# A change to a kernel

A Trainium2 kernel in Tile for eight cores. Each change is traced through the code before it is run; then its result is given, and at the end why.

## The inputs

From the reference program:

~~~python
kernel_name = 'mk_sandwich_d2_jaxref_r8_e1bb50'
~~~

The reference program's inputs, by name, type and shape, before any split over the cores:

~~~text
L0_attn_data: bfloat16 [2, 1024, 128]
L0_attn_W_qkv: bfloat16 [128, 3072]
L0_attn_b_qkv: bfloat16 [3072]
L0_attn_W_out: bfloat16 [1024, 128]
L0_attn_b_out: bfloat16 [128]
L0_ffn_enc_W: bfloat16 [128, 256]
L0_ffn_enc_b: bfloat16 [256]
L0_ffn_s2c_W: bfloat16 [256, 64]
L0_ffn_s2c_b: bfloat16 [64]
L0_ffn_rW1: bfloat16 [64, 64]
L0_ffn_rb1: bfloat16 [64]
L0_ffn_rW2: bfloat16 [64, 8]
L0_ffn_rb2: bfloat16 [8]
L0_ffn_We1: bfloat16 [8, 64, 128]
L0_ffn_be1: bfloat16 [8, 128]
L0_ffn_We2: bfloat16 [8, 128, 64]
L0_ffn_be2: bfloat16 [8, 64]
L0_ffn_c2s_W: bfloat16 [64, 256]
L0_ffn_c2s_b: bfloat16 [256]
L0_ffn_dec_W: bfloat16 [256, 128]
L0_ffn_dec_b: bfloat16 [128]
L0_ffn_ln_g: bfloat16 [128]
L0_ffn_ln_b: bfloat16 [128]
L1_attn_w_qkv: bfloat16 [384, 128]
L1_attn_b_qkv: bfloat16 [384]
L1_attn_w_o: bfloat16 [128, 128]
L1_attn_b_o: bfloat16 [128]
L1_ffn_Wr: bfloat16 [128, 8]
L1_ffn_W1: bfloat16 [8, 128, 512]
L1_ffn_b1: bfloat16 [8, 512]
L1_ffn_W2: bfloat16 [8, 512, 128]
L1_ffn_b2: bfloat16 [8, 128]
~~~

## The kernel

This version passes the check below.

~~~python
import numpy as np
import ml_dtypes
import concourse.bass as bass
import concourse.tile as tile
from concourse import mybir
F32 = mybir.dt.float32
BF = mybir.dt.bfloat16
HF = mybir.dt.float16
I32 = mybir.dt.int32
U32 = mybir.dt.uint32
AF = mybir.ActivationFunctionType
ALU = mybir.AluOpType
AX = mybir.AxisListType
PSUM = bass.MemoryType.PSUM
def input_shard_spec():
    return {"L0_attn_data": ("core_a", None, None)}
SAFE = 60.0
def kernel(tc, ins, outs):
    nc = tc.nc
    out = outs[0]
    x = ins["L0_attn_data"]
    eye = np.eye(128, dtype=np.float32)
    hm = (np.arange(128)[:, None] % 8 == np.arange(128)[None, :] % 8).astype(np.float32)
    c_ident = nc.inline_tensor(eye.astype(np.float16), name="own_ident")
    blk = (np.arange(128)[:, None] // 32 == np.arange(4)[None, :]).astype(np.float32)
    c_misc = nc.inline_tensor(np.concatenate([eye, hm, blk], axis=1).astype(ml_dtypes.bfloat16), name="own_misc")
    with (
        tc.tile_pool(name="wp", bufs=1) as wp,
        tc.tile_pool(name="wk", bufs=2) as wk,
        tc.tile_pool(name="sm", bufs=4) as sm,
    ):
        def row1(ap):
            return ap.rearrange("(a n) -> a n", a=1)
        xk = wp.tile([128, 8, 128], BF, name="xk")
        xs = x[0].rearrange("(p b) d -> p b d", p=128)
        for hh, eng in ((0, nc.sync), (1, nc.scalar)):
            eng.dma_start(out=xk[:, hh * 4:hh * 4 + 4, :], in_=xs[:, hh * 4:hh * 4 + 4, :])
        pid = nc.partition_id()
        grp = pid // 4
        qi = pid % 4
        wqkv = wp.tile([128, 3, 256], BF, name="wqkv")
        nc.sync.dma_start(
            out=wqkv[:],
            in_=ins["L0_attn_W_qkv"][:, :].rearrange("d (s c) -> d s c", s=3)[:, :, bass.ds(qi * 256, 256)],
        )
        ident = wp.tile([128, 128], HF, name="ident")
        nc.sync.dma_start(out=ident[:], in_=c_ident[:, :])
        bq = ins["L0_attn_b_qkv"]
        bcolb = wp.tile([128, 2], BF, name="bcolb")
        nc.sync.dma_start(out=bcolb[:], in_=bq[0:1024].rearrange("(n w) -> w n", w=128)[:, bass.ds(qi * 2, 2)])
        bvb = wp.tile([128, 4, 64], BF, name="bvb")
        nc.sync.dma_start(
            out=bvb[:].rearrange("p h d -> p (h d)"), in_=row1(bq[2048:3072])[:, bass.ds(qi * 256, 256)].to_broadcast([128, 256]),
        )
        dum = wp.tile([1, 4], F32, name="dum")
        ones = wp.tile([1, 256], BF, name="ones")
        nc.gpsimd.memset(ones[:], 1.0)
        wrm = wp.tile([128, 512], HF, name="wrm")
        nc.gpsimd.memset(wrm[:], 0.0)
        vA = wp.tile([128, 8, 4, 65], HF, name="vA")
        nc.gpsimd.memset(vA[:, :, :, 64:65], 1.0)
        nc.scalar.activation(dum[0:1, 0:1], ones[0:1, 0:1], AF.Exp)
        mhalf = wp.tile([128, 4], F32, name="mhalf")
        nc.gpsimd.memset(mhalf[:], -0.5)
        wout = wp.tile([128, 2, 128], BF, name="wout")
        wo_all = ins["L0_attn_W_out"][:, :].rearrange("(j p) d -> p j d", p=128)
        nc.sync.dma_start(out=wout[:], in_=wo_all[:, bass.ds(qi * 2, 2), :])
        misc = wp.tile([128, 260], BF, name="misc")
        nc.sync.dma_start(out=misc[:], in_=c_misc[:, :])
        identb = misc[:, 0:128]
        hmask = misc[:, 128:256]
        blk32 = misc[:, 256:260]
        xo = wp.tile([128, 2, 128], BF, name="xo")
        nc.sync.dma_start(
            out=xo[:],
            in_=x[0].rearrange("(p q b) d -> p q b d", p=128, q=4)[:, bass.ds(qi, 1), :, :],
        )
        rows = wp.tile([1, 2048], BF, name="rows")
        ro = {}
        o = 0
        def addrow(key, ap, n):
            nonlocal o
            ro[key] = (o, n)
            nc.sync.dma_start(out=rows[0:1, o:o + n], in_=ap)
            o += n
        def R(key, i=0, w=None):
            a, n = ro[key]
            w = n if w is None else w
            return rows[0:1, a + i * w:a + i * w + w]
        addrow("b_out", row1(ins["L0_attn_b_out"][:]), 128)
        addrow("enc_b", row1(ins["L0_ffn_enc_b"][:]), 256)
        addrow("s2c_b", row1(ins["L0_ffn_s2c_b"][:]), 64)
        addrow("be2", ins["L0_ffn_be2"][:, :].rearrange("(a e) m -> a (e m)", a=1), 512)
        addrow("c2s_b", row1(ins["L0_ffn_c2s_b"][:]), 256)
        addrow("dec_b", row1(ins["L0_ffn_dec_b"][:]), 128)
        addrow("b1qkv", row1(ins["L1_attn_b_qkv"][:]), 384)
        addrow("b_o", row1(ins["L1_attn_b_o"][:]), 128)
        b2 = wp.tile([128, 128], BF, name="b2")
        g32 = wp.tile([128, 2, 32], HF, name="g32")
        encw = wp.tile([128, 256], BF, name="encw")
        s2cw = wp.tile([128, 2, 64], BF, name="s2cw")
        rw1 = wp.tile([128, 64], BF, name="rw1")
        rw2 = wp.tile([65, 8], BF, name="rw2")
        we1 = wp.tile([128, 8, 128], BF, name="we1")
        we2 = wp.tile([128, 8, 64], BF, name="we2")
        c2sw = wp.tile([128, 256], BF, name="c2sw")
        decw = wp.tile([128, 2, 128], BF, name="decw")
        lng = wp.tile([128, 2, 128], BF, name="lng")
        wqkv1 = wp.tile([128, 3, 128], BF, name="wqkv1")
        wo1 = wp.tile([128, 128], BF, name="wo1")
        wr = wp.tile([128, 8], BF, name="wr")
        w1 = wp.tile([128, 8, 512], HF, name="w1")
        w1a = wp.tile([128, 8, 512], BF, name="w1a")
        w1b = wp.tile([128, 8, 512], BF, name="w1b")
        w2 = wp.tile([128, 8, 4, 128], BF, name="w2")
        send = wp.tile([128, 8, 258], HF, name="send")
        recv = wp.tile([128, 8, 258], HF, name="recv")
        wall = wp.tile([128, 3072], BF, name="wall")
        woall = wp.tile([64, 16, 128], BF, name="woall")
        ball = wp.tile([1, 3072], BF, name="ball")
        def late_loads():
            q = nc.sync
            for t in (rw1, we1):
                nc.gpsimd.memset(t[64:128], 0.0)
            q.dma_start(out=wall[:], in_=ins["L0_attn_W_qkv"][:, :])
            q.dma_start(out=woall[:], in_=ins["L0_attn_W_out"][:, :].rearrange("(h p) d -> p h d", p=64))
            q.dma_start(out=ball[:], in_=row1(bq[:]))
            q.dma_start(out=encw[:], in_=ins["L0_ffn_enc_W"][:, :])
            q.dma_start(out=s2cw[:], in_=ins["L0_ffn_s2c_W"][:, :].rearrange("(j p) d -> p j d", p=128))
            q.dma_start(out=rw1[0:64, :], in_=ins["L0_ffn_rW1"][:, :])
            q.dma_start(out=rw1[64:65, :], in_=row1(ins["L0_ffn_rb1"][:]))
            q.dma_start(out=rw2[0:64, :], in_=ins["L0_ffn_rW2"][:, :])
            q.dma_start(out=rw2[64:65, :], in_=row1(ins["L0_ffn_rb2"][:]))
            q.dma_start(out=we1[0:64, :, :], in_=ins["L0_ffn_We1"][:, :, :].rearrange("e m h -> m e h"))
            q.dma_start(out=we1[64:65, :, :].rearrange("a e h -> a (e h)"), in_=ins["L0_ffn_be1"][:, :].rearrange("(a e) h -> a (e h)", a=1))
            q.dma_start(out=we2[:], in_=ins["L0_ffn_We2"][:, :, :].rearrange("e h m -> h e m"))
            for a in range(2):
                q.dma_start(out=c2sw[a * 64:(a + 1) * 64, :], in_=ins["L0_ffn_c2s_W"][:, :])
            q.dma_start(out=decw[:], in_=ins["L0_ffn_dec_W"][:, :].rearrange("(j p) d -> p j d", p=128))
            for i, k in enumerate(("L0_ffn_ln_g", "L0_ffn_ln_b")):
                q.dma_start(out=lng[:, i, :], in_=row1(ins[k][:]).to_broadcast([128, 128]))
            q.dma_start(out=wqkv1[:], in_=ins["L1_attn_w_qkv"][:, :].rearrange("(j p) d -> p j d", p=128))
            q.dma_start(out=wo1[:], in_=ins["L1_attn_w_o"][:, :])
            q.dma_start(out=wr[:], in_=ins["L1_ffn_Wr"][:, :])
            W1 = ins["L1_ffn_W1"]
            q.dma_start(out=w1a[1:128, :, :], in_=W1[:, 1:128, :].rearrange("e d h -> d e h"))
            q.dma_start(out=w1a[0:1, :, :].rearrange("a e h -> a (e h)"), in_=ins["L1_ffn_b1"][:, :].rearrange("(a e) h -> a (e h)", a=1))
            nc.gpsimd.memset(ct[64:128, :], 0.0)
            nc.gpsimd.memset(ct[64:65, :], 1.0)
            nc.gpsimd.memset(rt[64:65, :], 1.0)
            nc.gpsimd.memset(g32[:], 0.0)
            nc.gpsimd.memset(b2[:], 0.0)
            for k in range(4):
                q.dma_start(out=b2[k * 32:k * 32 + 8, :], in_=ins["L1_ffn_b2"][:, :])
            nc.gpsimd.memset(w1b[0:1, :, :], 0.0)
            q.dma_start(out=w1b[1:128, :, :], in_=W1[:, 0:1, :].rearrange("e a h -> a e h").to_broadcast([127, 8, 512]))
            for e in range(8):
                nc.gpsimd.tensor_tensor(w1[:, e, :], w1a[:, e, :], w1b[:, e, :], ALU.subtract)
            q.dma_start(out=w2[:], in_=ins["L1_ffn_W2"][:, :, :].rearrange("e (n p) d -> p e n d", p=128))
        ct = wp.tile([128, 256], HF, name="ct")
        rt = wp.tile([65, 256], HF, name="rt")
        iota = wp.tile([128, 8], U32, name="iota")
        nc.gpsimd.iota(iota[:], [[1, 8]], base=0, channel_multiplier=0)
        def moments(src, n, tag):
            st = sm.tile([128, n, 6], F32, name="st_" + tag)
            mv = sm.tile([128, n, 2], F32, name="mv_" + tag)
            for b in range(n):
                nc.vector.bn_stats(st[:, b, :], src(b))
            for b in range(n):
                nc.vector.bn_aggr(mv[:, b, :], st[:, b, :])
            return mv
        def rsqrt(var, n, tag):
            rs = sm.tile([128, n], F32, name="rs_" + tag)
            v = sm.tile([128, n], F32, name="v_" + tag)
            nc.vector.tensor_scalar(v[:], var, 1e-5, None, ALU.add)
            nc.gpsimd.tensor_tensor(rs[:], v[:], mhalf[:, 0:n], ALU.pow)
            return rs
        def stats(src, n, tag):
            mv = moments(src, n, tag)
            return mv, rsqrt(mv[:, :, 1], n, tag)
        def norm(dst, src, mv, rs, b):
            nc.vector.tensor_scalar(dst, src, mv[:, b, 0:1], rs[:, b:b + 1], ALU.subtract, ALU.mult)
        ET = mybir.EngineType
        order = tc.manual_schedule(engines={ET.PE, ET.Activation, ET.DVE, ET.Pool})
        order.__enter__()
        pool_y = tc.tile_pool(name="psY", bufs=1, space=PSUM)
        psY = pool_y.__enter__()
        with (
            tc.tile_pool(name="psS", bufs=2, space=PSUM) as psS,
            tc.tile_pool(name="psO", bufs=1, space=PSUM) as psO,
            tc.tile_pool(name="psP", bufs=2, space=PSUM) as psP,
            tc.tile_pool(name="pp", bufs=3) as pp,
        ):
            def keep_warm(n):
                t = psP.tile([128, 512], F32, name="warm0", tag="p")
                for i in range(n):
                    nc.tensor.matmul(t[:], wrm[:, 0:128], wrm[:])
            xnT = wp.tile([128, 1024], HF, name="xnT")
            keep_warm(9)
            st01 = [stats(lambda b: xk[:, g * 4 + b, :], 4, "a%d" % g) for g in range(2)]
            bcol = wp.tile([128, 2], F32, name="bcol")
            nc.gpsimd.tensor_copy(bcol[:], bcolb[:])
            nc.gpsimd.memset(send[:], 0.0)
            qT = wp.tile([128, 4, 2, 256], HF, name="qT")
            kT = wp.tile([128, 2, 1024], HF, name="kT")
            def proj_k(j, g, eng):
                k_ps = psP.tile([128, 512], F32, name="k_ps", tag="p")
                nc.tensor.matmul(k_ps[:], wqkv[:, 1, j * 128:(j + 1) * 128], xnT[:, g * 512:(g + 1) * 512])
                if eng == 0:
                    nc.scalar.copy(kT[:, j, g * 512:(g + 1) * 512], k_ps[:])
                else:
                    nc.vector.tensor_copy(kT[:, j, g * 512:(g + 1) * 512], k_ps[:])
            xns, tps = [], []
            for g in range(2):
                mv, rs = st01[g]
                xn = wp.tile([128, 4, 128], HF, name="xn%d" % g)
                nmr = sm.tile([128, 1], F32, name="nmr%d" % g)
                nc.vector.scalar_tensor_tensor(nmr[:], mv[:, 3, 0:1], -1.0, rs[:, 3:4], ALU.mult, ALU.mult)
                for b in range(3):
                    norm(xn[:, b, :], xk[:, g * 4 + b, :], mv, rs, b)
                nc.scalar.activation(xn[:, 3, :], xk[:, g * 4 + 3, :], AF.Identity, bias=nmr[:], scale=rs[:, 3:4])
                tp = psP.tile([128, 512], HF, name="tp", tag="p")
                for b in (0, 1, 3, 2):
                    if g == 1 and b == 3:
                        proj_k(0, 0, 0)
                    nc.tensor.transpose(tp[:, b * 128:(b + 1) * 128], xn[:, b, :], ident[:])
                if g == 0:
                    keep_warm(4)
                    nc.scalar.copy(xnT[:, 0:512], tp[:])
                else:
                    nc.vector.tensor_copy(xnT[:, 512:1024], tp[:])
            def chunk(c):
                return (qi + (1 + c)) % 4 if c < 3 else qi
            def proj_q(c, j):
                q_ps = psP.tile([128, 256], F32, name="q_ps", tag="p")
                nc.tensor.matmul(q_ps[:], wqkv[:, 0, j * 128:(j + 1) * 128], xnT[:, bass.ds(chunk(c) * 256, 256)])
                nc.vector.tensor_scalar(qT[:, c, j, :], q_ps[:], bcol[:, j:j + 1], None, ALU.add)
            def proj_v(k2):
                ps, tag = ((psY, "yps"), (psO, "ops"), (psP, "p"), (psP, "p"))[k2]
                v_ps = ps.tile([128, 2, 4, 64], F32, name="v_ps", tag=tag)
                for k in range(2):
                    kb = k2 * 2 + k
                    nc.tensor.matmul(v_ps[:, k, :, :], xnT[:, kb * 128:(kb + 1) * 128], wqkv[:, 2, :])
                nc.vector.tensor_tensor(
                    vA[:, k2 * 2:k2 * 2 + 2, :, 0:64], v_ps[:], bvb[:].unsqueeze(1).to_broadcast([128, 2, 4, 64]), ALU.add,
                )
            S, P, O, Y, ON, OT = {}, {}, {}, {}, {}, {}
            def emit_S(g, dummies=0):
                u, cc = divmod(g, 4)
                c, j = divmod(u, 2)
                t = S[g] = psS.tile([128, 2, 2, 256], F32, name="S")
                for i in range(dummies):
                    nc.tensor.matmul(t[:, 0, :, :].rearrange("p k q -> p (k q)"), wrm[:, 0:128], wrm[:])
                for k in range(2):
                    kb = cc * 2 + k
                    for h in range(2):
                        nc.tensor.matmul(
                            t[:, h, k, :],
                            kT[h * 64:(h + 1) * 64, j, kb * 128:(kb + 1) * 128],
                            qT[h * 64:(h + 1) * 64, c, j, :],
                        )
            def emit_exp(g):
                u, cc = divmod(g, 4)
                if cc == 0:
                    P[u] = pp.tile([128, 2, 8, 256], BF, name="P")
                nc.scalar.activation(P[u][:, :, cc * 2:cc * 2 + 2, :], S.pop(g)[:], AF.Exp, scale=0.125)
            def emit_AV(g):
                u, cc = divmod(g, 4)
                c, j = divmod(u, 2)
                if cc == 0:
                    O[u] = psO.tile([128, 4, 65], F32, name="ops", tag="ops")
                for k in range(2):
                    kb = cc * 2 + k
                    for h in range(2):
                        for qb in range(2):
                            nc.tensor.matmul(
                                O[u][:, qb * 2 + h, :],
                                P[u][:, h, kb, qb * 128:(qb + 1) * 128],
                                vA[:, kb, j * 2 + h, :],
                                start=(kb == 0 and h == 0 and qb == 0), stop=(kb == 7), skip_group_check=True,
                            )
            def post1(u):
                ops = O.pop(u)
                ri = sm.tile([128, 4], F32, name="ri")
                nc.vector.reciprocal(ri[:], ops[:, :, 64])
                on = ON[u] = wk.tile([128, 4, 64], HF, name="on")
                nc.vector.tensor_tensor(on[:], ops[:, :, 0:64], ri[:].unsqueeze(2).to_broadcast([128, 4, 64]), ALU.mult)
            def post2(u, ps=None, tag="p"):
                on = ON.pop(u)
                tp = (ps or psP).tile([128, 256], HF, name="otp", tag=tag)
                for qb in range(2):
                    nc.tensor.transpose(tp[:, qb * 128:(qb + 1) * 128], on[:, qb * 2:qb * 2 + 2, :].rearrange("p a b -> p (a b)"), ident[:])
                oT = OT[u] = wk.tile([128, 256], HF, name="oT")
                nc.vector.tensor_copy(oT[:], tp[:])
            def post3(u):
                c, j = divmod(u, 2)
                oT = OT.pop(u)
                if j == 0:
                    Y[c] = psY.tile([128, 2, 128], F32, name="yps", tag="yps")
                for qb in range(2):
                    nc.tensor.matmul(
                        Y[c][:, qb, :], oT[:, qb * 128:(qb + 1) * 128], wout[:, j, :],
                        start=(j == 0 and qb == 0), stop=(j == 1), skip_group_check=True,
                    )
                if j == 1 and c < 3:
                    nc.vector.tensor_copy(
                        send[:, bass.ds(grp * 4 + chunk(c), 1), 0:256].rearrange("p a f -> p (a f)"),
                        Y[c][:].rearrange("p a b -> p (a b)"),
                    )
            mq = wp.tile([128, 4, 2], F32, name="mq")
            mm = wp.tile([128, 4], F32, name="mm")
            def bound_q(c):
                nc.vector.tensor_reduce(mq[:, c, :], qT[:, c, :, :], axis=AX.X, op=ALU.max, apply_absolute_value=True)
            mk = wp.tile([128, 2, 2], F32, name="mk")
            def bound_k(j, i):
                nc.vector.tensor_reduce(
                    mk[:, i, j:j + 1], kT[:, j, i * 512:(i + 1) * 512], axis=AX.X, op=ALU.max, apply_absolute_value=True,
                )
            hsel = wp.tile([128, 2], F32, name="hsel")
            nc.gpsimd.memset(hsel[:], 0.0)
            nc.gpsimd.memset(hsel[0:64, 0:1], 1.0)
            nc.gpsimd.memset(hsel[64:128, 1:2], 1.0)
            onec = wp.tile([128, 1], F32, name="onec")
            nc.gpsimd.memset(onec[:], 1.0)
            msq = wp.tile([128, 2, 4], F32, name="msq")
            def bound1():
                nc.vector.tensor_reduce(mm[:, 0:2], mq[:].rearrange("p c j -> p j c"), axis=AX.X, op=ALU.max)
                nc.vector.tensor_tensor(mm[:, 2:4], mk[:, 0, :], mk[:, 1, :], ALU.max)
                for i in range(2):
                    nc.vector.scalar_tensor_tensor(msq[:, i, :], mm[:], hsel[:, i:i + 1], mm[:], ALU.mult, ALU.mult)
            def bound2():
                nrm = psP.tile([1, 2, 4], F32, name="nrm", tag="p")
                nc.tensor.matmul(nrm[:].rearrange("a i c -> a (i c)"), onec[:], msq[:].rearrange("p i c -> p (i c)"))
                qn = sm.tile([1, 2, 2], F32, name="qn")
                nc.vector.tensor_copy(qn[:], nrm[:, :, 0:2])
                prod = sm.tile([1, 2, 2], F32, name="prod")
                nc.vector.tensor_tensor(prod[:], qn[:], nrm[:, :, 2:4], ALU.mult)
                ok = sm.tile([1, 4], F32, name="okf")
                nc.vector.tensor_scalar(ok[:], prod[:].rearrange("a i c -> a (i c)"), (8.0 * SAFE) ** 2, None, ALU.is_le)
                allok = sm.tile([1, 1], F32, name="allok")
                nc.vector.tensor_reduce(allok[:], ok[:], axis=AX.X, op=ALU.min)
                nc.vector.tensor_scalar(
                    send[0:1, :, 256:257].rearrange("a s f -> a (s f)"), allok[:].to_broadcast([1, 8]), -1.0, 1.0, ALU.mult, ALU.add,
                )
            def add_recv():
                yf = Y[3][:].rearrange("p a b -> p (a b)")
                for b in range(2):
                    nc.tensor.matmul(Y[3][:, b, :], ones[0:1, 0:128], R("b_out"), start=False, stop=False, skip_group_check=True)
                for s in range(4):
                    nc.tensor.matmul(
                        yf, ident[:], recv[:, bass.ds(grp * 4 + s, 1), 0:256].rearrange("p a f -> p (a f)"),
                        start=False, stop=False, skip_group_check=True,
                    )
            def exchange():
                with tc.collective(replica_groups=[list(range(8))], shared_outs=[recv[:]], sems=1) as cc:
                    (rsem,) = cc.sems
                    cc.remote_dma_broadcast_einops(recv[:], send[:], remote_sem=rsem, rearrange="R p S f -> S p R f")
                    cc.wait_inc(rsem, 16, acquire=[recv[:]])
            w1T = wp.tile([128, 3, 128], BF, name="w1T")
            woT = wp.tile([128, 128], BF, name="woT")
            wop = wp.tile([128, 128], BF, name="wop")
            def prep_l1():
                tw = psP.tile([128, 3, 128], BF, name="tw", tag="p")
                for s in range(3):
                    nc.tensor.transpose(tw[:, s, :], wqkv1[:, s, :], identb)
                nc.scalar.copy(w1T[:], tw[:])
                nc.gpsimd.tensor_copy(wop[:].rearrange("d (j h) -> d h j", h=8), wo1[:].rearrange("d (h j) -> d h j", h=8))
                two = psP.tile([128, 128], BF, name="two", tag="p")
                nc.tensor.transpose(two[:], wop[:], identb)
                nc.scalar.copy(woT[:], two[:])
            nmx = wp.tile([128, 2], F32, name="nmx")
            vxe = wp.tile([128, 2], F32, name="vxe")
            xo64 = wp.tile([128, 2, 128], F32, name="xo64")
            def stats_xo():
                mvx = moments(lambda b: xo[:, b, :], 2, "xo")
                nc.vector.tensor_scalar(nmx[:], mvx[:, :, 0], -1.0, None, ALU.mult)
                nc.vector.tensor_scalar(vxe[:], mvx[:, :, 1], 1e-5, None, ALU.add)
                nc.vector.tensor_scalar(xo64[:], xo[:], 1.0 / 64, None, ALU.mult)
            fill = {g: [] for g in range(40)}
            proj_q(0, 0)
            proj_k(0, 1, 0)
            proj_v(0)
            proj_v(1)
            emit_S(0)
            emit_S(1)
            proj_q(0, 1)
            proj_k(1, 0, 1)
            fill[0] += [lambda: proj_k(1, 1, 1), late_loads]
            fill[1] += [lambda: proj_v(2)]
            fill[2] += [lambda: proj_v(3)]
            av = {30: 31}
            for a in range(30):
                av[a] = a // 2 * 2 + 2
            for u in range(7):
                fill[4 * u + 4] += [lambda u=u: post1(u)]
                fill[4 * u + 6] += [lambda u=u: post2(u)]
                fill[4 * u + 8 if u < 6 else 31] += [lambda u=u: post3(u)]
            for c, st in ((1, 4), (2, 12), (3, 20)):
                fill[st] += [lambda c=c: proj_q(c, 0)]
                fill[st + 2] += [lambda c=c: proj_q(c, 1)]
            for st, j, i in ((11, 0, 0), (13, 0, 1), (14, 1, 0), (15, 1, 1)):
                fill[st] += [lambda j=j, i=i: bound_k(j, i)]
            for st, c in ((17, 0), (19, 1), (21, 2), (22, 3)):
                fill[st] += [lambda c=c: bound_q(c)]
            fill[23] += [bound1]
            fill[26] += [bound2]
            fill[27] += [stats_xo]
            fill[28] += [exchange]
            for g in range(32):
                emit_exp(g)
                first = g < 6
                if first:
                    emit_S(g + 2)
                for f in fill[g] if g < 4 else []:
                    f()
                for a in range(31):
                    if av[a] == g:
                        emit_AV(a)
                for f in fill[g] if g >= 4 else []:
                    f()
                if not first and g < 30:
                    emit_S(g + 2)
            emit_AV(31)
            flag = wp.tile([1, 1], I32, name="flag")
            nc.vector.tensor_reduce(flag[:], recv[0:1, :, 256], axis=AX.X, op=ALU.max)
            post1(7)
            prep_l1()
            add_recv()
            yps = Y[3]
        unsafe = nc.values_load(
            flag[0:1, 0:1], min_val=0, max_val=1, skip_runtime_bounds_check_because="the flag is a maximum over zeros and ones",
        )
        with tc.If(unsafe != 0):
            with (
                tc.tile_pool(name="fbS", bufs=1, space=PSUM) as fbS,
                tc.tile_pool(name="fbP", bufs=2, space=PSUM) as fbP,
                tc.tile_pool(name="fbO", bufs=1, space=PSUM) as fbO,
                tc.tile_pool(name="fbs", bufs=2) as fbs,
                tc.tile_pool(name="fb1", bufs=1) as fb1,
            ):
                nc.vector.memset(ON[7][:], 0.0)
                for b in range(2):
                    nc.tensor.matmul(yps[:, b, :], ones[0:1, 0:128], R("b_out"), start=(b == 0), stop=False, skip_group_check=True)
                with tc.For_i(0, 16) as h:
                    qh = fb1.tile([64, 256], F32, name="qh")
                    kh = fb1.tile([64, 1024], F32, name="kh")
                    vh = fb1.tile([128, 8, 64], BF, name="vh")
                    t = fbP.tile([64, 256], F32, name="fq", tag="f")
                    nc.tensor.matmul(t[:], ball[0:1, bass.ds(h * 64, 64)], ones[0:1, :], start=True, stop=False)
                    nc.tensor.matmul(t[:], wall[:, bass.ds(h * 64, 64)], xnT[:, bass.ds(qi * 256, 256)], start=False, stop=True)
                    nc.vector.tensor_copy(qh[:], t[:])
                    for g in range(2):
                        t = fbP.tile([64, 512], F32, name="fk", tag="f")
                        nc.tensor.matmul(t[:], wall[:, bass.ds(h * 64 + 1024, 64)], xnT[:, g * 512:(g + 1) * 512])
                        nc.vector.tensor_copy(kh[:, g * 512:(g + 1) * 512], t[:])
                    t = fbP.tile([128, 8, 64], F32, name="fv", tag="f")
                    for kb in range(8):
                        nc.tensor.matmul(t[:, kb, :], ones[0:1, 0:128], ball[0:1, bass.ds(h * 64 + 2048, 64)], start=True, stop=False)
                        nc.tensor.matmul(t[:, kb, :], xnT[:, kb * 128:(kb + 1) * 128], wall[:, bass.ds(h * 64 + 2048, 64)], start=False, stop=True)
                    nc.vector.tensor_copy(vh[:], t[:])
                    for b in range(2):
                        sc = fbS.tile([128, 1024], F32, name="fsc")
                        for g in range(2):
                            nc.tensor.matmul(sc[:, g * 512:(g + 1) * 512], qh[:, b * 128:(b + 1) * 128], kh[:, g * 512:(g + 1) * 512])
                        mx = fbs.tile([128, 1], F32, name="fmx")
                        nc.vector.tensor_reduce(mx[:], sc[:], axis=AX.X, op=ALU.max)
                        nm = fbs.tile([128, 1], F32, name="fnm")
                        nc.vector.tensor_scalar(nm[:], mx[:], -0.125, None, ALU.mult)
                        pr = fbs.tile([128, 1024], HF, name="fpr")
                        ssum = fbs.tile([128, 1], F32, name="fsum")
                        nc.scalar.activation(pr[:], sc[:], AF.Exp, bias=nm[:], scale=0.125, accum_out=ssum[:])
                        ri = fbs.tile([128, 1], F32, name="fri")
                        nc.vector.reciprocal(ri[:], ssum[:])
                        pt = fbs.tile([128, 8, 128], HF, name="fpt")
                        for g in range(2):
                            t = fbP.tile([128, 4, 128], HF, name="ftp", tag="f")
                            for kb in range(4):
                                nc.tensor.transpose(t[:, kb, :], pr[:, (g * 4 + kb) * 128:(g * 4 + kb + 1) * 128], ident[:])
                            nc.vector.tensor_copy(pt[:, g * 4:g * 4 + 4, :], t[:])
                        o = fbO.tile([128, 64], F32, name="fo")
                        for kb in range(8):
                            nc.tensor.matmul(o[:], pt[:, kb, :], vh[:, kb, :], start=(kb == 0), stop=(kb == 7))
                        on = fbs.tile([128, 64], HF, name="fon")
                        nc.vector.tensor_scalar(on[:], o[:], ri[:], None, ALU.mult)
                        t = fbP.tile([64, 128], HF, name="fot", tag="f")
                        nc.tensor.transpose(t[:], on[:], ident[:])
                        ot = fbs.tile([64, 128], HF, name="fotS")
                        nc.vector.tensor_copy(ot[:], t[:])
                        nc.tensor.matmul(
                            yps[:, b, :], ot[:], woall[:, bass.ds(h, 1), :].rearrange("p a d -> p (a d)"),
                            start=False, stop=False, skip_group_check=True,
                        )
        if True:
            nc.scalar.activation(dum[0:1, 1:2], ones[0:1, 0:1], AF.Sigmoid)
            n4 = wp.tile([128, 2, 128], HF, name="n4")
            nc.gpsimd.memset(n4[:, :, 0:1], 1.0)
            def warm(t, n, src=None):
                src = wrm if src is None else src
                for i in range(n):
                    nc.tensor.matmul(t, src[:, 0:t.shape[0]], src[:, 0:t.shape[1]])
            def mid(y, base, tag, n=None, during=None):
                X, nm, ve, X64 = base
                mv = moments(lambda b: y[:, b, :], 2, tag)
                def col(name):
                    return sm.tile([128, 2], F32, name=name + "_" + tag)
                v, rs, rv, nmu, cov, vv, ve2, rs2, nm2 = [col(k) for k in ("v", "rs", "rv", "nmu", "cov", "vv", "ve", "rs2", "nm2")]
                nc.vector.tensor_scalar(v[:], mv[:, :, 1], 1e-5, None, ALU.add)
                nc.gpsimd.tensor_tensor(rs[:], v[:], mhalf[:, 0:2], ALU.pow)
                nc.vector.tensor_scalar(nmu[:], mv[:, :, 0], -1.0, None, ALU.mult)
                nc.vector.reciprocal(rv[:], v[:])
                junk = wk.tile([128, 2, 128], BF, name="junk")
                def covar(b):
                    nc.vector.scalar_tensor_tensor(
                        junk[:, b, :], y[:, b, :], mv[:, b, 0:1], X64[:, b, :], ALU.subtract, ALU.mult, accum_out=cov[:, b:b + 1],
                    )
                covar(0)
                nc.vector.tensor_tensor(vv[:], mv[:, :, 1], rv[:], ALU.mult)
                covar(1)
                if during is not None:
                    during(junk[:].rearrange("p b d -> p (b d)"))
                nc.vector.tensor_tensor(vv[:], vv[:], ve[:], ALU.add)
                for b in range(2):
                    nc.vector.scalar_tensor_tensor(ve2[:, b:b + 1], cov[:, b:b + 1], rs[:, b:b + 1], vv[:, b:b + 1], ALU.mult, ALU.add)
                nc.gpsimd.tensor_tensor(rs2[:], ve2[:], mhalf[:, 0:2], ALU.pow)
                for b in range(2):
                    nc.vector.scalar_tensor_tensor(nm2[:, b:b + 1], nmu[:, b:b + 1], rs[:, b:b + 1], nm[:, b:b + 1], ALU.mult, ALU.add)
                xx = wp.tile([128, 2, 128], F32, name="x_" + tag)
                for b in range(2):
                    nc.vector.scalar_tensor_tensor(xx[:, b, :], y[:, b, :], rs[:, b:b + 1], X[:, b, :], ALU.mult, ALU.add)
                last = n is not None
                lo = 1 if last else 0
                if last:
                    x64 = wk.tile([128, 2, 128], F32, name="xc")
                    for b in range(2):
                        nc.scalar.activation(x64[:, b, :], xx[:, b, :], AF.Identity, bias=nm2[:, b:b + 1])
                if n is None:
                    n = wk.tile([128, 2, 128], HF, name="n_" + tag)
                for b in range(2):
                    nc.vector.tensor_scalar(n[:, b, lo:], xx[:, b, lo:], nm2[:, b:b + 1], rs2[:, b:b + 1], ALU.add, ALU.mult)
                if not last:
                    x64 = wk.tile([128, 2, 128], F32, name="x64_" + tag)
                    nc.scalar.activation(x64[:], xx[:], AF.Copy, scale=1.0 / 64)
                return (xx, nm2, ve2, x64), n, rs2
        def transposed(ps, n, tag, fill=None):
            tp = ps.tile([128, 256], HF, name="tp_" + tag, tag="a")
            nT = wk.tile([128, 256], HF, name="nT_" + tag)
            for b in range(2):
                nc.tensor.transpose(tp[:, b * 128:(b + 1) * 128], n[:, b, :], ident[:])
            nc.vector.tensor_copy(nT[:], tp[:])
            if fill is not None:
                warm(fill, 3)
            return nT
        def gates(lg, dt, tag, sigmoid, between=lambda: None):
            mx = sm.tile([128, 2, 8], F32, name="mx_" + tag)
            ix = sm.tile([128, 2, 8], U32, name="ix_" + tag)
            for b in range(2):
                nc.vector.max(mx[:, b, :], lg[:, b, :])
            d = sm.tile([128, 2], F32, name="d_" + tag)
            nc.vector.scalar_tensor_tensor(d[:], mx[:, :, 0], -1.0, mx[:, :, 1], ALU.mult, ALU.subtract)
            for b in range(2):
                nc.vector.max_index(ix[:, b, :], mx[:, b, :], lg[:, b, :])
            if not sigmoid:
                nc.vector.tensor_scalar(d[:], d[:], 0.5, None, ALU.mult)
            t = sm.tile([128, 2, 8], F32, name="t_" + tag)
            between()
            for b in range(2):
                nc.scalar.activation(
                    t[:, b, :], lg[:, b, :], AF.Sigmoid if sigmoid else AF.Tanh, bias=d[:, b:b + 1], scale=2.0 if sigmoid else 1.0,
                )
            e = sm.tile([128, 2, 2, 8], F32, name="e_" + tag)
            nc.vector.tensor_tensor(
                e[:], iota[:].unsqueeze(1).unsqueeze(1).to_broadcast([128, 2, 2, 8]),
                ix[:, :, 0:2].unsqueeze(3).to_broadcast([128, 2, 2, 8]), ALU.is_equal,
            )
            m = sm.tile([128, 2, 8], F32, name="m_" + tag)
            nc.vector.tensor_tensor(m[:], e[:, :, 0, :], e[:, :, 1, :], ALU.add)
            g = sm.tile([128, 2, 8], dt, name="g_" + tag)
            if sigmoid:
                nc.vector.tensor_tensor(g[:], t[:], m[:], ALU.mult)
            else:
                nc.vector.tensor_scalar(m[:], m[:], 0.5, None, ALU.mult)
                nc.vector.scalar_tensor_tensor(g[:], t[:], 1.0, m[:], ALU.add, ALU.mult)
            return g
        on1 = ones[0:1, 0:128]
        with (
            tc.tile_pool(name="psA", bufs=2, space=PSUM) as psA,
            tc.tile_pool(name="psB", bufs=2, space=PSUM) as psB,
            tc.tile_pool(name="psH", bufs=2, space=PSUM) as psH,
            tc.tile_pool(name="psW2", bufs=1, space=PSUM) as psW,
        ):
            wt = psW.tile([128, 256], F32, name="warm_c")
            post2(7, psA, "a")
            warm(wt[:], 4)
            post3(7)
            warm(wt[:], 7)
            enc = [psB.tile([128, 256], F32, name="enc%d" % i, tag="b") for i in range(2)]
            for i in range(2):
                nc.tensor.matmul(enc[i][:], R("enc_b", i, 128), ones[0:1, :], start=True, stop=False)
            sp = [wk.tile([128, 256], HF, name="sp%d" % i) for i in range(2)]
            eos = []
            for hf in range(2):
                eo = psH.tile([128, 2, 4, 64], F32, name="eo", tag="h")
                for b in range(2):
                    nc.tensor.matmul(eo[:, b, :, :], on1, R("be2", hf, 256), start=(b == 0), stop=False, skip_group_check=True)
                eos.append(eo)
            ct_ps = psA.tile([64, 256], F32, name="ct_ps", tag="a")
            nc.tensor.matmul(ct_ps[:], R("s2c_b"), ones[0:1, :], start=True, stop=False)
            b1, n2, _ = mid(yps, (xo, nmx, vxe, xo64), "a", during=lambda t: warm(wt[:], 9, t))
            n2T = transposed(psA, n2, "c", wt[:])
            for i in range(2):
                nc.tensor.matmul(enc[i][:], encw[:, i * 128:(i + 1) * 128], n2T[:], start=False, stop=True)
                nc.scalar.activation(sp[i][:], enc[i][:], AF.Sigmoid)
            warm(wt[:], 3)
            for i in range(2):
                nc.tensor.matmul(ct_ps[:], s2cw[:, i, :], sp[i][:], start=False, stop=(i == 1))
            nc.vector.tensor_copy(ct[0:64, :], ct_ps[:])
            r_ps = psA.tile([64, 256], F32, name="r_ps", tag="a")
            warm(wt[:], 5)
            nc.tensor.matmul(r_ps[:], rw1[:], ct[:])
            nc.scalar.activation(rt[0:64, :], r_ps[:], AF.Tanh)
            hT = wk.tile([128, 8, 256], HF, name="hT")
            hp = []
            def emit_h0(e2):
                ps, tag = (psY, "yps") if e2 == 2 else (psB, "b")
                h_ps = ps.tile([128, 2, 256], F32, name="h_ps", tag=tag)
                for e in range(2):
                    nc.tensor.matmul(h_ps[:, e, :], we1[:, e2 * 2 + e, :], ct[:])
                hp.append(h_ps)
            def relu(e2):
                if e2 == 0:
                    nc.vector.tensor_scalar(hT[:, 0:2, :], hp[0][:], 0.0, None, ALU.max)
                else:
                    nc.scalar.activation(hT[:, e2 * 2:e2 * 2 + 2, :], hp[e2][:], AF.Relu)
            emit_h0(0)
            relu(0)
            emit_h0(1)
            relu(1)
            lg = psA.tile([128, 2, 8], F32, name="lg", tag="a")
            for b in range(2):
                nc.tensor.matmul(lg[:, b, :], rt[:, b * 128:(b + 1) * 128], rw2[:])
            emit_h0(2)
            emit_h0(3)
            g = gates(lg, HF, "m0", True, lambda: relu(2))
            relu(3)
            of_ps = psA.tile([128, 256], F32, name="of_ps", tag="a")
            eg = wk.tile([128, 2, 8, 64], HF, name="eg")
            for hf in range(2):
                if hf == 1:
                    smp = [ps.tile([128, 256], F32, name="sm%d" % i, tag=tag) for i, (ps, tag) in enumerate(((psB, "b"), (psY, "yps")))]
                    for i in range(2):
                        nc.tensor.matmul(smp[i][:], R("c2s_b", i, 128), ones[0:1, :], start=True, stop=False)
                    warm(wt[:], 2)
                for b in range(2):
                    for e in range(4):
                        nc.tensor.matmul(
                            eos[hf][:, b, e, :], hT[:, hf * 4 + e, b * 128:(b + 1) * 128], we2[:, hf * 4 + e, :],
                            start=False, stop=True, skip_group_check=True,
                        )
                for b in range(2):
                    nc.vector.tensor_tensor(
                        eg[:, b, hf * 4:hf * 4 + 4, :], eos[hf][:, b, :, :],
                        g[:, b, hf * 4:hf * 4 + 4].unsqueeze(2).to_broadcast([128, 4, 64]), ALU.mult,
                    )
            warm(wt[:], 4)
            for hf in range(2):
                for b in range(2):
                    for e in range(hf * 4, hf * 4 + 4, 2):
                        nc.tensor.matmul(
                            of_ps[:, b * 128:(b + 1) * 128], eg[:, b, e:e + 2, :].rearrange("p a m -> p (a m)"), ident[:],
                            start=(hf == 0 and b == 0 and e == 0), stop=(e == 6), skip_group_check=True,
                        )
            of = wk.tile([128, 256], HF, name="of")
            nc.vector.tensor_copy(of[:], of_ps[:])
            sp2 = [wk.tile([128, 256], HF, name="sp2%d" % i) for i in range(2)]
            de_ps = psA.tile([128, 2, 128], F32, name="de_ps", tag="a")
            for b in range(2):
                nc.tensor.matmul(de_ps[:, b, :], on1, R("dec_b"), start=(b == 0), stop=False, skip_group_check=True)
            warm(wt[:], 2)
            for i in range(2):
                nc.tensor.matmul(smp[i][:], c2sw[:, i * 128:(i + 1) * 128], of[:], start=False, stop=True)
                nc.scalar.activation(sp2[i][:], smp[i][:], AF.Sigmoid)
            warm(wt[:], 2)
            for i in range(2):
                for b in range(2):
                    nc.tensor.matmul(de_ps[:, b, :], sp2[i][:, b * 128:(b + 1) * 128], decw[:, i, :], start=False, stop=(i == 1), skip_group_check=True)
            kvp = [psB.tile([128, 256], F32, name="kv%d" % b, tag="b") for b in range(2)]
            for b in range(2):
                nc.tensor.matmul(kvp[b][:], on1, R("b1qkv")[:, 128:384], start=True, stop=False)
            q_ps = psH.tile([128, 256], F32, name="q1_ps", tag="h")
            nc.tensor.matmul(q_ps[:], R("b1qkv")[:, 0:128], ones[0:1, :], start=True, stop=False)
            y1_ps = psH.tile([128, 2, 128], F32, name="y1_ps", tag="h")
            for b in range(2):
                nc.tensor.matmul(y1_ps[:, b, :], on1, R("b_o"), start=(b == 0), stop=False, skip_group_check=True)
            warm(wt[:], 24)
            de = wk.tile([128, 2, 128], F32, name="de")
            nc.scalar.activation(de[:], de_ps[:], AF.Sigmoid)
            nc.scalar.activation(dum[0:1, 2:3], de[0:1, 0, 0:1], AF.Gelu)
            mv, rs = stats(lambda b: de[:, b, :], 2, "d")
            w = wk.tile([128, 2, 128], F32, name="w")
            z = wk.tile([128, 2, 128], F32, name="z")
            for b in range(2):
                nc.vector.scalar_tensor_tensor(w[:, b, :], de[:, b, :], mv[:, b, 0:1], lng[:, 0, :], ALU.subtract, ALU.mult)
            for b in range(2):
                nc.vector.scalar_tensor_tensor(z[:, b, :], w[:, b, :], rs[:, b:b + 1], lng[:, 1, :], ALU.mult, ALU.add)
            b2x, n3, _ = mid(z, b1, "b", during=lambda t: warm(wt[:], 13, t))
            n3T = transposed(psA, n3, "f", wt[:])
            kv = [wk.tile([128, 256], HF, name="kvs%d" % b) for b in range(2)]
            for b in range(2):
                nc.tensor.matmul(kvp[b][:], n3T[:, b * 128:(b + 1) * 128], w1T[:, 1:3, :].rearrange("p a b -> p (a b)"), start=False, stop=True)
            nc.scalar.copy(kv[0][:], kvp[0][:])
            nc.vector.tensor_copy(kv[1][:], kvp[1][:])
            nc.tensor.matmul(q_ps[:], w1T[:, 0, :], n3T[:], start=False, stop=True)
            q1 = wk.tile([128, 256], HF, name="q1")
            KV_ps = psA.tile([128, 128], F32, name="KV_ps", tag="a")
            for b in range(2):
                nc.tensor.matmul(KV_ps[:], kv[b][:, 128:256], kv[b][:, 0:128], start=(b == 0), stop=(b == 1))
            KVf = wk.tile([128, 128], HF, name="KVf")
            nc.vector.scalar_tensor_tensor(KVf[:], KV_ps[:], 1.0 / 64, hmask, ALU.mult, ALU.mult)
            nc.scalar.activation(q1[:], q_ps[:], AF.Copy, scale=64.0)
            G_ps = psA.tile([128, 128], F32, name="G_ps", tag="a")
            warm(wt[:], 3)
            nc.tensor.matmul(G_ps[:], KVf[:], woT[:])
            warm(wt[:], 12)
            G = wk.tile([128, 128], HF, name="G")
            nc.vector.tensor_copy(G[:], G_ps[:])
            Ga = wp.tile([128, 8, 128], HF, name="Ga")
            with tc.collective(replica_groups=[list(range(8))], shared_outs=[Ga[:]], sems=1) as cc:
                (gsem,) = cc.sems
                cc.remote_dma_broadcast_einops(Ga[:], G[:], remote_sem=gsem, repeat="R p f -> S p R f")
                cc.wait_inc(gsem, 16, acquire=[Ga[:]])
            for b in range(2):
                for s in range(4):
                    nc.tensor.matmul(
                        y1_ps[:, b, :], q1[:, b * 128:(b + 1) * 128],
                        Ga[:, bass.ds(grp * 4 + s, 1), :].rearrange("p a f -> p (a f)"),
                        start=False, stop=(s == 3), skip_group_check=True,
                    )
            warm(wt[:], 26)
            b3, _, n4rs = mid(y1_ps, b2x, "g", n4)
        pool_y.__exit__(None, None, None)
        with (
            tc.tile_pool(name="psG", bufs=3, space=PSUM) as psG,
            tc.tile_pool(name="gp", bufs=4) as gp,
            tc.tile_pool(name="psE", bufs=2, space=PSUM) as psE,
        ):
            n4l = wk.tile([128, 2, 128], HF, name="n4l")
            n4c = b3[3]
            def low(b):
                nc.vector.scalar_tensor_tensor(n4l[:, b, :], n4c[:, b, :], n4rs[:, b:b + 1], n4[:, b, :], ALU.mult, ALU.subtract)
            low(0)
            n4T = transposed(psE, n4, "h")
            low(1)
            acc = wp.tile([128, 2, 128], F32, name="acc")
            def emit_h(e):
                h = psG.tile([128, 4, 256], F32, name="h1", tag="g")
                for n in range(4):
                    nc.tensor.matmul(h[:, n, :], w1[:, e, n * 128:(n + 1) * 128], n4T[:])
                return h
            def emit_gelu(h):
                ge = gp.tile([128, 4, 256], HF, name="ge")
                nc.scalar.activation(ge[:], h[:], AF.Gelu)
                return ge
            def emit_y(e, ge):
                ye = psE.tile([128, 4 if e == 3 else 2, 128], F32, name="ye", tag="a")
                for b in range(2):
                    for n in range(4):
                        nc.tensor.matmul(ye[:, b, :], ge[:, n, b * 128:(b + 1) * 128], w2[:, e, n, :], start=(n == 0), stop=(n == 3))
                if e == 3:
                    for b in range(2):
                        nc.tensor.matmul(ye[:, 2 + b, :], gD[:, b, :, :].rearrange("p k r -> p (k r)"), b2[:])
                for b in range(2):
                    if e == 0:
                        nc.vector.tensor_scalar(acc[:, b, :], ye[:, b, :], g1[:, b, e:e + 1], None, ALU.mult)
                    else:
                        nc.vector.scalar_tensor_tensor(acc[:, b, :], ye[:, b, :], g1[:, b, e:e + 1], acc[:, b, :], ALU.mult, ALU.add)
                if e == 3:
                    nc.vector.tensor_tensor(acc[:], ye[:, 2:4, :], acc[:], ALU.add)
            ges = {}
            ges[0] = emit_gelu(emit_h(0))
            tpl = psE.tile([128, 256], HF, name="tp_l", tag="a")
            n4lT = wk.tile([128, 256], HF, name="nT_l")
            for b in range(2):
                nc.tensor.transpose(tpl[:, b * 128:(b + 1) * 128], n4l[:, b, :], ident[:])
            nc.vector.tensor_copy(n4lT[:], tpl[:])
            h1 = emit_h(1)
            lg1 = psE.tile([128, 2, 8], F32, name="lg1", tag="a")
            for b in range(2):
                for a, nT in enumerate((n4T, n4lT)):
                    nc.tensor.matmul(lg1[:, b, :], nT[:, b * 128:(b + 1) * 128], wr[:], start=(a == 0), stop=(a == 1))
            ges[1] = emit_gelu(h1)
            g1 = gates(lg1, F32, "m1", False)
            ges[2] = emit_gelu(emit_h(2))
            gT = wk.tile([128, 2, 32], HF, name="gT")
            gD = wk.tile([128, 2, 4, 32], HF, name="gD")
            xf = wk.tile([128, 2, 128], F32, name="xf")
            for e in range(8):
                emit_y(e, ges.pop(e))
                if e < 5:
                    ges[e + 3] = emit_gelu(emit_h(e + 3))
                if e == 1:
                    nc.vector.tensor_copy(g32[:, :, 0:8], g1[:])
                    nc.vector.transpose(gT[:].rearrange("p b c -> p (b c)"), g32[:].rearrange("p b c -> p (b c)"))
                    nc.vector.tensor_tensor(
                        gD[:], gT[:].unsqueeze(2).to_broadcast([128, 2, 4, 32]),
                        blk32.unsqueeze(1).unsqueeze(3).to_broadcast([128, 2, 4, 32]), ALU.mult,
                    )
                    sh = sm.tile([128, 2], F32, name="sh")
                    nc.vector.tensor_tensor(sh[:], b3[1][:], nmx[:], ALU.subtract)
                    for b in range(2):
                        nc.vector.tensor_scalar(xf[:, b, :], b3[0][:, b, :], sh[:, b:b + 1], None, ALU.add)
            mv, rs = stats(lambda b: acc[:, b, :], 2, "i")
            ac = wk.tile([128, 2, 128], F32, name="ac")
            for b in range(2):
                nc.vector.tensor_scalar(ac[:, b, :], acc[:, b, :], mv[:, b, 0:1], None, ALU.subtract)
            x4 = wp.tile([128, 2, 128], BF, name="x4")
            for b in range(2):
                nc.vector.scalar_tensor_tensor(x4[:, b, :], ac[:, b, :], rs[:, b:b + 1], xf[:, b, :], ALU.mult, ALU.add)
            xa = wp.tile([128, 8, 256], BF, name="xa")
            xf4 = x4[:].rearrange("p b d -> p (b d)")
            quarters = [slice(i * 32, i * 32 + 32) for i in range(4)]
            ov = out.rearrange("n (p b) d -> p n (b d)", p=128)
            with tc.collective(replica_groups=[list(range(8))], shared_outs=[xa[:]], sems=4) as cc:
                for h, sem in zip(quarters, cc.sems):
                    cc.remote_dma_broadcast_einops(xa[h], xf4[h], remote_sem=sem, repeat="R p f -> S p R f")
                for i, (h, sem) in enumerate(zip(quarters, cc.sems)):
                    cc.wait_inc(sem, 16, acquire=[xa[h]])
                    (nc.sync, nc.scalar)[i % 2].dma_start(
                        out=ov[h], in_=xa[h].rearrange("p (n r) f -> p n (r f)", n=2),
                    )
        order.__exit__(None, None, None)
~~~

## The check

Each version is built for the chip and then run in the instruction-level simulator with its race detector on. The run must end, and the outputs must be finite and agree with the reference within bounds. A version can fail by a data race, a semaphore race, a deadlock, NaN or inf, wrong values, a read of memory that it has not written, or a refusal by the build. The simulator fills memory that was never written with NaN and refuses most reads of bytes that still belong to an earlier tile. Tile gives a tile its slot at its first write; tiles of one tag take their slots in the order in which the code first writes them, while other ready work may be reordered; a deadlock over slots is found when the kernel is built. The race detector takes semaphore waits and drains, with what follows from them, as order. Queue order serves between TensorE's matmuls and transposes, except in the row-tile case below; on another engine it does not order a compute instruction's write after an earlier compute instruction's read, whatever the distance. It also counts as data races, when nothing orders them, two engines on one PSUM bank and 32-partition quadrant, reads included; two matmuls from different row tiles of one tiling mode into one bank and quadrant; and two Pool instructions in which different Q7 cores both read or both write the same 16 partitions, the cores being counted from each operand's start partition. A wait on an engine's compute instruction covers its earlier compute instructions. Most reads of SBUF or PSUM bytes last written under another tensor's name are refused, padding included.

## Change 1, to the kernel above

~~~diff
--- before.py
+++ after.py
@@ -395,20 +395,19 @@
                 fill[4 * u + 4] += [lambda u=u: post1(u)]
                 fill[4 * u + 6] += [lambda u=u: post2(u)]
                 fill[4 * u + 8 if u < 6 else 31] += [lambda u=u: post3(u)]
-            for c, st in ((1, 4), (2, 12), (3, 20)):
-                fill[st] += [lambda c=c: proj_q(c, 0)]
-                fill[st + 2] += [lambda c=c: proj_q(c, 1)]
+            for c, j, st in ((1, 0, 3), (1, 1, 7), (2, 0, 11), (2, 1, 15), (3, 0, 19), (3, 1, 21)):
+                fill[st] += [lambda c=c, j=j: proj_q(c, j)]
             for st, j, i in ((11, 0, 0), (13, 0, 1), (14, 1, 0), (15, 1, 1)):
                 fill[st] += [lambda j=j, i=i: bound_k(j, i)]
-            for st, c in ((17, 0), (19, 1), (21, 2), (22, 3)):
+            for st, c in ((17, 0), (19, 1), (21, 2), (23, 3)):
                 fill[st] += [lambda c=c: bound_q(c)]
-            fill[23] += [bound1]
+            fill[25] += [bound1]
             fill[26] += [bound2]
             fill[27] += [stats_xo]
             fill[28] += [exchange]
             for g in range(32):
                 emit_exp(g)
-                first = g < 6
+                first = g < 4
                 if first:
                     emit_S(g + 2)
                 for f in fill[g] if g < 4 else []:
~~~

### Trace

1. The hunks, in order.
 - Projection loop: `proj_q(c, j)` moves from steps 4/6, 12/14, 20/22 to 3/7, 11/15, 19/21. It touches `qT[:, c, j, :]`, `xnT`, and psP tag "p".
 - `bound_q(3)` moves from step 22 to 23. It touches `mq[:, 3, :]` and `qT[:, 3]`.
 - `bound1` moves from 23 to 25. It touches `mm`, `msq`, `mk`, `mq`.
 - `first = g < 6` becomes `g < 4`. At g=4 and g=5 `emit_S(g + 2)` now follows the AVs and fills. It touches psS tag "S" (2 slots of 2 banks).

2. Is each `qT` part written before its first S? `u, cc = divmod(g, 4)` and `c, j = divmod(u, 2)` put the first reader of (c, j) at S index 8c+4j, emitted at step 8c+4j-2.
 - (1,0): read by S(8) at step 6, written at 3.
 - (1,1): S(12) at step 10, written at 7.
 - (2,0): S(16) at 14, written at 11.
 - (2,1): S(20) at 18, written at 15.
 - (3,0): S(24) at 22, written at 19.
 - (3,1): S(28) at 26, written at 21.
 The tightest margin is three steps. The (0, j) parts are written before the loop. No part is read unwritten.

3. Step 3 is a step with g < 4, so its fill runs through `for f in fill[g] if g < 4 else []`, once, right after `emit_S(5)`. The second fill line takes only g >= 4, so nothing is run twice or dropped. Every new key lies inside `range(40)`.

4. Could the tag "p" slots jam under the manual order? Its users near the start are `proj_k(1, 1, 1)` at fill[0], `proj_v(2)` at fill[1], `proj_v(3)` at fill[2], then `q_ps` at fill[3]. `q_ps` takes the slot of `proj_v(2)`, whose DVE add into `vA` is already ahead of it in code order, and that add depends only on earlier matmuls and the `bvb` load. Later, step 7's `q_ps` comes after post2(0)'s `otp` at step 6, which is copied to `oT` in the same call. Each "p" tile of the fills is fully consumed inside the call that makes it, so no cycle forms.

5. Reordered S at g=4. ACT has exp(4); PE then has AV(2), AV(3), S(6). S(6) takes the slot of S(4), freed by exp(4). exp(4) needs S(4), emitted at step 2. AV(2) and AV(3) need exp(2) and exp(3), plus `vA` blocks 4 to 7 from proj_v(2) and proj_v(3), emitted at steps 1 and 2. `post1(0)` reads O[0] after AV(3).
 At g=5, exp(5) reads S(5), emitted at step 3 under the `first` arm; S(7) then waits for exp(5). At g=6, exp(6) pops S[6], put there at g=4. Every `S.pop(g)` finds its entry, and no engine waits on something queued behind itself.

6. Are S(0) to S(31) each emitted once? S(0) and S(1) come before the loop; g=0..3 give S(2) to S(5) by the first arm; g=4..29 give S(6) to S(31) by `if not first and g < 30`. The two arms are disjoint, so each is emitted once.

7. Bounds. bound_q(0) at 17 reads parts written before the loop; bound_q(1) at 19 reads those of 3 and 7; bound_q(2) at 21 reads 11 and 15; bound_q(3) at 23 reads 19 and 21. `bound1` at 25 reads all four `mq` parts, and `mk` from steps 11 to 15. `bound2` at 26 reads `msq` and writes the flags into `send`; `exchange` at 28 follows, appended after post3(5). The flag therefore still covers all four chunks and ships in time.

8. Data races or PSUM conflicts? The new neighbours on DVE and PE work on Tile-managed tiles, whose dependencies Tile turns into semaphores, except between TensorE's matmuls and transposes, where queue order serves. `q_ps` is 1 KiB in its own bank; psS 4, psP 2, psO 1 and psY 1 still make 8 banks. S matmuls of h=0 and h=1 come from different row tiles, but `t[:, h, k, :]` puts each h in its own 2 KiB bank, and that line is untouched.

9. Operands, shapes and dtypes are unchanged; `proj_q` is called with the same six argument pairs, so the values are the same. Nothing found in steps 2 to 8 fails. The riskiest new access is S(6) reusing the slot of S(4) after the AVs, closed by `emit_exp(g)` opening each trip. The forecast is a pass.

Verdict before the run: it passes the check (chance of passing: 96 in 100).

### Result

The version passed the check.

## Why change 1 passed

A near version read memory that it had not written, or went out of bounds:

~~~text
concourse.bass_interp.WorkerFailure: Worker process crashed during simulation: 1 (exit code 1), 2 (exit code 1), 3 (exit code 1), 4 (exit code 1), 5 (exit code 1), 6 (exit code 1), 7 (exit code 1), 8 (exit code 1)
Worker 1 raised RuntimeError: Attempt to read data for sbuf tensor qT_232 (id: 56) accessed memory that's partially uninitialized
(The other workers' errors are in this exception's `raised`, and on stderr.)
~~~

From that version to this one:

~~~diff
--- before.py
+++ after.py
@@ -396,9 +396,9 @@
                 fill[4 * u + 6] += [lambda u=u: post2(u)]
                 fill[4 * u + 8 if u < 6 else 31] += [lambda u=u: post3(u)]
-            for c, j, st in ((1, 0, 3), (1, 1, 7), (2, 0, 11), (2, 1, 15), (3, 0, 19), (3, 1, 23)):
+            for c, j, st in ((1, 0, 3), (1, 1, 7), (2, 0, 11), (2, 1, 15), (3, 0, 19), (3, 1, 21)):
                 fill[st] += [lambda c=c, j=j: proj_q(c, j)]
             for st, j, i in ((11, 0, 0), (13, 0, 1), (14, 1, 0), (15, 1, 1)):
                 fill[st] += [lambda j=j, i=i: bound_k(j, i)]
-            for st, c in ((17, 0), (19, 1), (21, 2), (22, 3)):
+            for st, c in ((17, 0), (19, 1), (21, 2), (23, 3)):
                 fill[st] += [lambda c=c: bound_q(c)]
             fill[25] += [bound1]
@@ -408,5 +408,5 @@
             for g in range(32):
                 emit_exp(g)
-                first = g < 6
+                first = g < 4
                 if first:
                     emit_S(g + 2)
~~~

The bounds give the most fragile order. `bound_q(c)` reduces `qT[:, c, :, :]`, so it needs both j parts of chunk c written. The fills run in code order under `tc.manual_schedule` for PE, Activation, DVE and Pool, and `tensor_reduce` is a DVE instruction.

In this version `proj_q(3, 1)` is at step 21 and `bound_q(3)` at 23, so both halves, from steps 19 and 21, exist before the read. The kernel before the change had both calls at step 22, with the projection appended to the list first; that order protected it. The other pairs also hold: chunk 1 is written at 3 and 7 and read at 19, chunk 2 at 11 and 15 and read at 21. `bound1` at 25 follows all four.

The near version put `proj_q(3, 1)` at 23 and left `bound_q(3)` at 22, so the DVE reduced a `qT` of which the j=1 part of chunk 3 was not yet written. The message says `qT_232` is "partially uninitialized"; it names no instruction, but only the S matmuls and `bound_q` read `qT`, every S matmul there still follows its projection, S(28) coming at step 26, and the other three `bound_q` calls stand at the same steps as here, after their writes, which leaves `bound_q(3)` as the reader. The rule is the checker's: a `tensor_reduce` may not read memory never written.

The move of `emit_S` is harmless: slot reuse by S(6) waits for exp(4), which opens the step.

On a chip. No chip run of this version is shown, and a pass in the simulator leaves that open.

The trace in hindsight. The forecast was right. Step 7 decided it: it pairs `bound_q(3)` at 23 with projections at 19 and 21, the pair that the near version had reversed at 22 and 23. The margins of step 2 recount to three, three, three, three, three and five steps, and the eight banks of step 8 add up. The closing step named S(6) reusing a slot as the riskiest access; the near run points instead to the `qT` read closed in step 7. The pass settles the open question of slot deadlock for tags "S" and "p" in this order.

To carry over. When writes of a buffer's parts are moved to new steps of a manually ordered schedule, list every reader of the buffer, the side computations too, and check that each comes after the last part that it reads is written.
